# A change to a kernel

A Trainium2 kernel in Tile. Each change is traced through the code before it is run; then its result is given, and at the end why.

## The inputs

The reference program's inputs, by name, type and shape:

~~~text
L0_attn_x: float32 [2, 1024, 256]
L0_attn_Wq: float32 [256, 256]
L0_attn_Wk: float32 [256, 256]
L0_attn_Wv: float32 [256, 256]
L0_attn_Wp: float32 [256, 256]
L0_attn_bp: float32 [256]
L0_ffn_W_fc: float32 [1024, 256]
L0_ffn_W_proj: float32 [256, 1024]
L1_attn_wq_a: float32 [192, 256]
L1_attn_q_a_ln_w: float32 [192]
L1_attn_wq_b: float32 [3072, 192]
L1_attn_wkv_a: float32 [128, 256]
L1_attn_kv_a_ln_w: float32 [64]
L1_attn_wkv_b: float32 [4096, 64]
L1_attn_wo: float32 [256, 2048]
L1_ffn_w1: float32 [704, 256]
L1_ffn_w2: float32 [704, 256]
L1_ffn_w3: float32 [256, 704]
~~~

## The kernel

This version passes the check below. Parts that the changes do not touch are left out, as marked.

~~~python
from contextlib import ExitStack
import concourse.bass as bass
import concourse.tile as tile
from concourse import mybir
from concourse._compat import with_exitstack
from concourse.masks import make_identity
F32 = mybir.dt.float32
BF16 = mybir.dt.bfloat16
AF = mybir.ActivationFunctionType
ALU = mybir.AluOpType
AX = mybir.AxisListType
P = 128
B, S, E = 2, 1024, 256
NT = B * S // P
TB = S // P
KC = E // P
SC = 512
H0, D0 = 16, 16
HID0 = 1024
NH, NOPE, ROPE, VH = 16, 128, 64, 128
LQ, LKV = 192, 64
R2 = LQ - P
NPAIR = NH // 2
# ... lines 24 to 26 left out
QK_SCALE = (NOPE + ROPE) ** -0.5
MASKED = -3.0e38
@with_exitstack
def two_layers(ctx: ExitStack, tc: tile.TileContext, a: dict, out: bass.AP):
# ... lines 31 to 33 left out
    const = ctx.enter_context(tc.tile_pool(name="const", bufs=1))
    small = ctx.enter_context(tc.tile_pool(name="small", bufs=8))
    main = ctx.enter_context(tc.tile_pool(name="main", bufs=1))
    dram1 = ctx.enter_context(tc.tile_pool(name="dram1", bufs=1, space=bass.MemoryType.DRAM))
    x1 = dram1.tile([B * S, E], F32, tag="x1", name="x1")
    x1_d = x1.rearrange("(n p) e -> p n e", p=P)
    x_sb = main.tile([P, NT, E], F32, tag="x", name="x_sb")
    EVEN_ODD = [slice(b * TB + k, (b + 1) * TB, 2) for b in range(B) for k in range(2)]
    def load_x(b):
        for at in EVEN_ODD[2 * b : 2 * b + 2]:
            nc.sync.dma_start(x_sb[:, at, :], x_d[:, at, :])
    load_x(0)
    ident = const.tile([P, P], F32, tag="ident", name="ident")
    make_identity(nc, ident)
    maskz = const.tile([P, SC], BF16, tag="maskz", name="maskz")
# ... lines 49 to 53 left out
    ones = const.tile([P, P], F32, tag="ones", name="ones")
    nc.gpsimd.memset(ones, 1.0)
    eps = {}
    for key, v in (("ln", 1e-5), ("rms0", 1.1920929e-07), ("rms1", 1e-6)):
        eps[key] = const.tile([P, 1], F32, tag=f"eps_{key}", name=f"eps_{key}")
        nc.gpsimd.memset(eps[key], v)
    nc.scalar.activation(small.tile([P, 1], F32, tag="root", name="root"), eps["ln"], AF.Sqrt)
    turn = [0]
    def copy_out(dst, src, scale=None):
        turn[0] += 1
        if turn[0] % 2:
            if scale is None:
                nc.vector.tensor_copy(dst, src)
            else:
                nc.vector.tensor_scalar(dst, src, scale, None, ALU.mult)
        else:
            nc.scalar.activation(dst, src, AF.Copy, scale=1.0 if scale is None else scale)
    QP = NPAIR // 2
    steps = [(b, i, g) for b in range(B) for i in range(TB - 1, TB // 2 - 1, -1) for g in range(2)]
    ready = {}
    def ahead(n):
        b, i, g = steps[n]
        pool = att if n % 2 else main
        qc = pool.tile([P, 2, 2 * QP * P], F32, tag="qc", name="qc").rearrange(
            "p k (h r t) -> p k h r t", h=2, r=QP
        )
        known = (b, i) == steps[0][:2]
        ready[b, i, g] = [
            Query(b, t, g, k if known else None, qc[:, k]) for k, t in enumerate((i, TB - 1 - i))
        ]
        return ready[b, i, g]
    class Query:
        def __init__(self, b, i, g, at, qc):
            self.b, self.i, self.g = b, i, g
            if at is not None:
                self.trig = trig[:, 2 * at], trig[:, 2 * at + 1]
            else:
                self.trig = tuple(
                    att.tile([P, P], F32, tag=key, name=key, bufs=2) for key in ("cosq", "sinq")
                )
                for t, key in zip(self.trig, ("cosq", "sinq")):
                    nc.sync.dma_start(t, a[key][:, i * P : (i + 1) * P])
            self.qc = qc
        def project(self, t):
            b, g = self.b, self.g
            tok = slice(self.i * P, (self.i + 1) * P)
            self.pe, self.lat = t[:, 0], t[:, 1]
            for r in range(QP):
                for dst, lo in ((self.pe, 0), (self.lat, R2)):
                    nc.tensor.matmul(
                        dst[:, r * P : (r + 1) * P], folded["w2"][lo : lo + R2, QP * g + r, :],
                        qnT[b][lo : lo + R2, 1, tok], start=(r == 0), stop=False,
                        tile_position=(lo, 0), skip_group_check=True,
                    )
            for dst, w in ((self.pe, wpe), (self.lat, folded["wm"])):
                for r in range(QP):
                    nc.tensor.matmul(
                        dst[:, r * P : (r + 1) * P], w[:, QP * g + r, :], qnT[b][:, 0, tok],
                        start=False, stop=(r == QP - 1), skip_group_check=True,
                    )
        def latent(self):
            for hh in range(2):
                nc.scalar.copy(
                    self.qc[0:64, hh].rearrange("p r t -> p (r t)"),
                    self.lat[64 * hh : 64 * hh + 64],
                )
        def rotate(self, engines=(nc.gpsimd, nc.gpsimd, nc.gpsimd), room=None):
            one, even, odd = engines
            cos, sin = (t.unsqueeze(1).to_broadcast([P, QP, P]) for t in self.trig)
            t1, t2 = room or (
                att.tile([P, QP, P], F32, tag=key, name=key) for key in ("t1", "t2")
            )
            nc.scalar.copy(t1.rearrange("p r t -> p (r t)"), self.pe)
            self.latent()
            for lo, hi in ((0, 64), (64, 0)):
                nc.scalar.copy(t2[lo : lo + 64], t1[hi : hi + 64])
            one.tensor_tensor(t1, t1, cos, ALU.mult)
            one.tensor_tensor(t2, t2, sin, ALU.mult)
            for hh in range(2):
                for x in range(2):
                    at = 64 * x + 32 * hh
                    (even, odd)[x].tensor_tensor(
                        self.qc[64 + 32 * x : 96 + 32 * x, hh], t1[at : at + 32],
                        t2[at : at + 32], ALU.add,
                    )
    with ExitStack() as scope:
        l0 = scope.enter_context(tc.tile_pool(name="l0", bufs=1))
        l0t = scope.enter_context(tc.tile_pool(name="l0t", bufs=2))
        ps0 = scope.enter_context(tc.tile_pool(name="ps0", bufs=1, space=bass.MemoryType.PSUM))
        dram = scope.enter_context(tc.tile_pool(name="dram0", bufs=1, space=bass.MemoryType.DRAM))
        NG = 4 * B
        GC = 4 * D0
        def ps_pair():
            return ps0.tile([P, 2, SC], F32, tag="s", name="ps_s", bufs=2)
        def ps_bank():
            return ps0.tile([P, SC], F32, tag="m", name="ps_m", bufs=3)
        def keep_warm(n):
            pt = ps_bank()
            for k in range(n):
                nc.tensor.matmul(pt[:, :P], ones, ones, start=(k == 0), stop=(k == n - 1))
        def temp(name):
            return l0t.tile([P, SC], F32, tag="temp", name=name, bufs=6)
        wqkv = main.tile([P, 8 * E], F32, tag="wC", name="wqkv")
# ... lines 157 to 159 left out
        wfc = main.tile([P, KC, HID0], F32, tag="wA", name="wfc")
        wpr = main.tile([P, HID0 // P, E], F32, tag="wB", name="wpr")
        wp = l0.tile([P, KC, E], F32, tag="wp", name="wp")
        bp = l0.tile([P, E], F32, tag="bp", name="bp")
        def load_rest():
            for t, key in ((bp, "bp"), (wpr, "wpr"), (wp, "wp")):
                nc.sync.dma_start(t, a[key])
        half1 = l0.tile([P, P], BF16, tag="half1", name="half1")
# ... lines 168 to 170 left out
        both = l0.tile([P, 2, H0, GC], F32, tag="stage", name="stage")
# ... lines 172 to 174 left out
        both = main.tile([P, 2, TB, P], F32, tag="qc", name="nmx")
# ... lines 176 to 179 left out
        xnT = [main.tile([P, KC, S], F32, tag=f"xnT{b}", name=f"xnT0_{b}") for b in range(B)]
        mv = l0.tile([P, NT, 2], F32, tag="ln_mv", name="ln_mv")
        rstd = l0.tile([P, NT], F32, tag="ln_rstd", name="ln_rstd")
        def ln_stat(n):
            st = small.tile([P, 6], F32, tag="ln_st", name="ln_st")
            nc.vector.bn_stats(st, x_sb[:, n, :])
            nc.vector.bn_aggr(mv[:, n, :], st)
        def ln_root(at):
            nc.scalar.activation(rstd[:, at], mv[:, at, 1], AF.Sqrt, bias=eps["ln"])
        def ln_stats(at):
            for n in range(*at.indices(NT)):
                ln_stat(n)
            ln_root(at)
        def ln_rstd(at):
            nc.vector.reciprocal(rstd[:, at], rstd[:, at])
        def four(g):
            return slice(4 * g, 4 * g + 4)
        def ln_norm(n, step=1, engine=nc.vector, home=None):
            xn = temp("xn") if home else l0t.tile([P, SC], F32, tag="xn", name="xn", bufs=1)
            for k in range(2):
                t = n + k * step
                engine.tensor_scalar(
                    xn[:, k * E : (k + 1) * E], x_sb[:, t, :], mv[:, t, 0:1], rstd[:, t : t + 1],
                    ALU.subtract, ALU.mult,
                )
            return xn
        def ln_turn(xnT, n, xn, step=1):
            pt = ps_bank()
            for k in range(2):
                for kc in range(KC):
                    nc.tensor.transpose(
                        pt[:, (2 * kc + k) * P : (2 * kc + k + 1) * P],
                        xn[:, k * E + kc * P : k * E + (kc + 1) * P], ident,
                    )
            at = n % TB
            to = xnT[n // TB].rearrange("p c (n t) -> p c n t", t=P)[:, :, at : at + step + 1 : step, :]
            nc.scalar.copy(to, pt.rearrange("p (c n t) -> p c n t", c=KC, n=2))
        def ternary(w):
            t = {}
            def begin():
                t["ab"] = l0t.tile([P, SC], BF16, tag="q_ab", name="q_ab", bufs=1)
                nc.scalar.activation(t["ab"], w, AF.Abs)
                t["sg"] = l0t.tile([P, SC], BF16, tag="q_sg", name="q_sg", bufs=1)
                nc.scalar.activation(t["sg"], w, AF.Sign)
            def scale():
                tot = ps_bank()
                nc.tensor.matmul(tot, half1, t["ab"], start=True, stop=True)
                t["sc"] = l0t.tile([P, SC], BF16, tag="q_sc", name="q_sc", bufs=1)
                nc.vector.tensor_scalar(t["sc"], tot, 1.0 / 64, 1e-8, ALU.mult, ALU.max)
                nc.vector.tensor_tensor(t["sg"], t["sg"], t["sc"], ALU.mult)
            def choose():
                nc.vector.scalar_tensor_tensor(
                    t["ab"], t["sc"], 0.5 + 1.0 / 512, t["ab"], ALU.mult, ALU.is_lt
                )
            def put():
                th = temp("q_th")
                nc.vector.tensor_tensor(th, t["ab"], t["sg"], ALU.mult)
                nc.gpsimd.tensor_tensor(th, th, w, ALU.subtract)
                nc.gpsimd.tensor_tensor(w, w, th, ALU.add)
            return begin, scale, choose, put
        rows = {}
        def project(g, i, engine=nc.scalar):
            b, h4 = divmod(g, 4)
            pw = ps_bank()
            for m in range(2):
                for kc in range(KC):
                    nc.tensor.matmul(
                        pw[:, m * E : (m + 1) * E], wqkv[:, i, kc, m * P : (m + 1) * P],
                        xnT[b][:, kc, :].rearrange("p (c h t) -> p c h t", c=4, h=4)[:, :, h4, :],
                        start=(kc == 0), stop=(kc == KC - 1),
                    )
            proj = temp("proj")
            scale = 0.25 if i == 0 else 1.0
            if engine is nc.scalar:
                nc.scalar.activation(proj, pw, AF.Copy, scale=scale)
            else:
                nc.vector.tensor_scalar(proj, pw, scale, None, ALU.mult)
            rows[g, i] = dram.tile([2 * P, E], F32, tag=f"rows{g}{i}", name=f"rows{g}{i}")
            queue = nc.scalar if (g, i) == (0, 0) else nc.sync
            queue.dma_start(
                rows[g, i].rearrange("(m p) t -> p m t", p=P), proj.rearrange("p (m t) -> p m t", m=2)
            )
        heads, values = {}, {}
        def fetch(g, i):
            src = rows[g, i].rearrange("(j d) t -> d j t", d=D0)
            for c in range(4):
                nc.sync.dma_start(stage[i][32 * c : 32 * c + D0], src[:, :, GC * c : GC * (c + 1)])
        def permute(g, i):
            t = l0t.tile([P, S], F32, tag=f"head{i}", name=f"head{i}_{g}", bufs=1 if i == 2 else 3)
            to, fro = t.rearrange("p (t j) -> p t j", j=H0), stage[i].rearrange("p j t -> p t j")
            if g == 0 and i == 1:
                nc.vector.tensor_copy(to, fro)
            elif (g == 0 and i == 0) or (g == 1 and i == 1):
                nc.scalar.copy(to, fro)
            else:
                nc.gpsimd.tensor_copy(to, fro)
            heads[g, i] = t
        def gather(g, i):
            fetch(g, i)
            permute(g, i)
        def turn_values(g, half):
            if half == 0:
                values[g] = l0t.tile([P, TB, P], F32, tag="v", name=f"v_{g}")
            vT = heads[g, 2]
            pt = ps_bank()
            for j in range(4):
                nc.tensor.transpose(
                    pt[:, j * P : (j + 1) * P], vT[:, (4 * half + j) * P : (4 * half + j + 1) * P], ident
                )
            nc.scalar.copy(
                values[g][:, 4 * half : 4 * half + 4, :].rearrange("p j d -> p (j d)"), pt
            )
        def quad(t, c, rows=32):
            return t[32 * c : 32 * c + rows]
        MAXIMA = [(3, 0), (2, 0), (1, 0), (0, 0)] + [(i, 0) for i in range(4, 8)] + [
            (i, SC) for i in (7, 6, 5, 4)
        ]
        WEIGHTS = [(0, j) for j in range(4)] + [(1, j) for j in range(8)]
        WIDTH = [512, 384, 256, 128] + [512] * 4 + [512, 384, 256, 128]
        def maxima(g, n, pair):
            i, k0 = MAXIMA[n]
            w = WIDTH[n]
            k, q = heads[g, 1], heads[g, 0]
            tiles = []
            two = ps_pair() if g == 0 else None
            for c in pair:
                t = ps_bank() if g else two[:, c % 2, :]
                nc.tensor.matmul(
                    t[:, :w], quad(q, c, D0)[:, i * P : (i + 1) * P], quad(k, c, D0)[:, k0 : k0 + w],
                    start=True, stop=True, tile_position=(32 * c, 0),
                )
                tiles.append(t)
            def reduce():
                for c, t in zip(pair, tiles):
                    dst = nmx[g % 2][:, i, 32 * c + D0 : 32 * c + D0 + 1]
                    if k0 + w == (i + 1) * P:
                        junk = temp("junk")
                        nc.vector.tensor_tensor_reduce(
                            junk[:, :w], t[:, :w], maskz[:, SC - w :], -1.0, dst if k0 else 3.0e38,
                            ALU.add, ALU.min, dst,
                        )
                    else:
                        nc.vector.tensor_reduce(dst, t[:, :w], AX.X, ALU.max, negate=True)
            return reduce
        def finish(g, half):
            q = heads[g, 0][:, half * SC : (half + 1) * SC]
            pt = ps_bank()
            for i in range(4):
                nc.tensor.transpose(pt[:, i * P : (i + 1) * P], nmx[g % 2][:, 4 * half + i, :], ident)
            nc.vector.tensor_tensor(q, q, pt, ALU.add)
        held, box = {}, {}
        ctx_n = l0.tile([P, TB, E], F32, tag="ctx_n", name="ctx_n")
        def scores(g, n, pair):
            iq, j = WEIGHTS[n]
            k, q = heads[g, 1], heads[g, 0]
            w = WIDTH[n]
            at = (4 * iq + 4) * P - w
            if (g, n) not in held:
                held[g, n] = l0t.tile([P, 4, SC], F32, tag="p", name="p", bufs=3)
            p = held[g, n]
            t = ps_pair()
            for c in pair:
                nc.tensor.matmul(
                    t[:, c % 2, :w], quad(k, c, D0 + 1)[:, j * P : (j + 1) * P],
                    quad(q, c, D0 + 1)[:, at : at + w],
                    start=True, stop=True, tile_position=(32 * c, 0),
                )
            def weights():
                nc.scalar.activation(p[:, pair[0] : pair[0] + 2, :w], t[:, :, :w], AF.Exp)
                if j >= 4 * iq:
                    nc.gpsimd.affine_select(
                        out=p[:, pair[0] : pair[0] + 2, :P], in_=p[:, pair[0] : pair[0] + 2, :P],
                        compare_op=ALU.is_ge, fill=0.0, base=0,
                        pattern=[[0, 2], [1, P]], channel_multiplier=-1,
                    )
            return weights
        def product(g, n):
            iq, j = WEIGHTS[n]
            w = WIDTH[n]
            p = held[g, n]
            if j == 0:
                box["o"] = ps0.tile([P, SC], F32, tag="o", name="ps_o")
            for c in range(4):
                nc.tensor.matmul(
                    quad(box["o"], c)[:, SC - w :], values[g][:, j, 32 * c : 32 * c + 32], p[:, c, :w],
                    start=(j == 0), stop=(j == 4 * iq + 3), tile_position=(0, 32 * c),
                )
        def take(g, iq):
            box["oT", g, iq] = temp("oT")
            nc.scalar.copy(box["oT", g, iq], box["o"])
        def close(g, iq):
# ... lines 371 to 376 left out
            rinv = l0t.tile([P, 4, 4], F32, tag="rinv0", name="rinv0")
# ... lines 378 to 383 left out
        def project_out(b, i):
# ... lines 385 to 389 left out
            ctxT = l0t.tile([P, 2, P], F32, tag="ctxT", name="ctxT")
            nc.scalar.copy(ctxT.rearrange("p m t -> p (m t)"), pt[:, : 2 * P])
            def rest():
                po = ps_bank()
                for m in range(2):
                    nc.tensor.matmul(
                        po[:, :E], ctxT[:, m, :], wp[:, m, :], start=(m == 0), stop=(m == 1)
                    )
                xt = x_sb[:, b * TB + i, :]
                nc.vector.tensor_tensor(xt, xt, po[:, :E], ALU.add)
            return rest
        NH0 = HID0 // P
        def ffn(n):
            f = {}
            def up(hc):
                if hc == 0:
                    f["acc"] = l0t.tile([P, SC], F32, tag="acc", name="acc")
                if hc % 2 == 0:
                    f["h", hc // 2] = l0t.tile([P, 2, SC], F32, tag="four", name="hT", bufs=4)
# ... lines 409 to 419 left out
                if hc == 0:
                    nc.gpsimd.tensor_tensor(f["acc"], h, h, ALU.mult)
                else:
                    sq = temp("sq")
                    nc.scalar.activation(sq, h, AF.Square)
                    nc.gpsimd.tensor_tensor(f["acc"], f["acc"], sq, ALU.add)
            def stat():
                pr = ps_bank()
                for t in range(4):
                    nc.tensor.matmul(
                        pr[:, t : t + 1], f["acc"][:, t * P : (t + 1) * P], ones[:, 0:1],
                        start=True, stop=True,
                    )
                f["rn"] = small.tile([P, 4], F32, tag="rn", name="rn")
                nc.scalar.activation(f["rn"], pr[:, 0:4], AF.Sqrt, bias=eps["rms0"], scale=1.0 / HID0)
                nc.vector.reciprocal(f["rn"], f["rn"])
            def down(t, e):
                po = ps_bank()
                cols = slice(e * P, (e + 1) * P)
                for hc in range(NH0):
# ... lines 440 to 442 left out
                    )
                    if t + e == 0 and hc == 4:
                        stat()
                xt = x_sb[:, 4 * n + t, cols]
                nc.vector.scalar_tensor_tensor(
                    xt, po[:, :P], f["rn"][:, t : t + 1], xt, ALU.mult, ALU.add
                )
            return [lambda hc=hc: up(hc) for hc in range(NH0)] + [
# ... lines 451 to 458 left out
        ]:
            weight_steps.append(ternary(w))
        xnT1, w1t, st = [], {}, {}
        ssq = l0.tile([P, NT], F32, tag="ssq", name="ssq")
        ssk = l0.tile([P, NT], F32, tag="ssk", name="ssk")
        kT = main.tile([P, B * S], F32, tag="kT", name="kT")
        def load1(key):
            if key == "w1":
                w1t[key] = main.tile([P, 2048], F32, tag="wC", name=key)[
# ... lines 468 to 470 left out
            elif key == "w2":
                w1t[key] = l0.tile([P, KC, HID1P], F32, tag="w2", name=key)
                nc.sync.dma_start(w1t[key], a[key])
            elif key == "w3":
                t = l0.tile([P, 2048], F32, tag="stage", name=key)
                w1t[key] = t[:, : HC1 * E].rearrange("p (c e) -> p c e", c=HC1)
                nc.sync.dma_start(w1t[key], a[key])
            else:
                t = l0t.tile([P, S], F32, tag="head2", name="wa", bufs=1)
                w1t[key] = t[:, : KC * 320].rearrange("p (c e) -> p c e", c=KC)
                nc.sync.dma_start(w1t[key], a[key])
                for k, shape in (("lnq", [P, 2]), ("lnkv", [P, LKV])):
                    w1t[k] = l0.tile(shape, F32, tag=k, name=k)
                    nc.sync.dma_start(w1t[k], a[k])
                for k in ("cosk", "sink"):
                    w1t[k] = l0.tile([P, TB, 32], F32, tag=k, name=k)
                    nc.sync.dma_start(w1t[k], a[k])
        def ternary1(key):
            f = {}
            def part(k):
                w = w1t[key].rearrange("p c h -> p (c h)")
                return w[:, k * SC : (k + 1) * SC]
            def total(k):
                if k == 0:
                    f["tot"] = small.tile([P, 3], F32, tag="tot", name="tot")
                nc.vector.tensor_reduce(
                    f["tot"][:, k : k + 1], part(k), AX.X, ALU.add, apply_absolute_value=True
                )
            def threshold():
                pt = ps_bank()
                for k in range(3):
                    nc.tensor.matmul(
                        pt[:, 0:1], ones, f["tot"][:, k : k + 1], start=(k == 0), stop=(k == 2)
                    )
                f["th"] = small.tile([P, 2], F32, tag="th", name="th")
                for x, sign in enumerate((0.5, -0.5)):
                    nc.vector.tensor_scalar(
                        f["th"][:, x : x + 1], pt[:, 0:1], sign / (HID1 * E), sign * 1e-8,
                        ALU.mult, ALU.add,
                    )
            def below(k):
                f["neg", k] = l0t.tile(
                    [P, SC], BF16, tag=("q_ab", "q_sg", "q_sc")[k], name="neg", bufs=1
                )
                nc.gpsimd.tensor_scalar(f["neg", k], part(k), f["th"][:, 1:2], None, ALU.is_lt)
            def put(k):
                nc.vector.scalar_tensor_tensor(
                    part(k), part(k), f["th"][:, 0:1], f["neg", k], ALU.is_gt, ALU.subtract
                )
# ... lines 520 to 524 left out
        def ffn1(n):
            f = {}
            def up(hc, i):
                if i == 0 and hc % 2 == 0:
                    if n < 3 or hc == 0:
                        f[hc // 2] = l0t.tile([P, 2, SC], F32, tag="four", name="hid", bufs=4)
                    else:
                        if hc == 2:
                            f["two"] = l0t.tile([P, 4, SC], F32, tag="p", name="hid", bufs=3)
# ... lines 534 to 541 left out
                if i == 0:
                    f["sg"] = l0t.tile([P, SC], F32, tag="acc", name="sg")
                    nc.scalar.activation(f["sg"], pw, AF.Tanh, scale=0.5)
                else:
                    nc.vector.scalar_tensor_tensor(
                        f[hc // 2][:, hc % 2, :], f["sg"], 1.0, pw, ALU.add, ALU.mult
                    )
            def down(t, e):
                po = ps_bank()
                cols = slice(e * P, (e + 1) * P)
                for hc in range(HC1):
                    nc.tensor.matmul(
                        po[:, :P], f[hc // 2][:, hc % 2, t * P : (t + 1) * P],
                        w1t["w3"][:, hc, cols], start=(hc == 0), stop=(hc == HC1 - 1),
                    )
                xt = x_sb[:, 4 * n + t, cols]
                nc.vector.scalar_tensor_tensor(xt, po[:, :P], 0.5, xt, ALU.mult, ALU.add)
                if t == 3 and e == 1:
                    nc.sync.dma_start(x1_d[:, 4 * n : 4 * n + 4, :], x_sb[:, 4 * n : 4 * n + 4, :])
            return [lambda hc=hc, i=i: up(hc, i) for hc in range(HC1) for i in range(2)] + [
                lambda t=t, e=e: down(t, e) for t in range(4) for e in range(2)
            ]
        def down1(n):
            b = n // TB
            if n % TB == 0:
                st["qa", b] = l0t.tile([P, 4, SC], F32, tag="p", name="qa", bufs=3).rearrange(
                    "p c s -> p (c s)"
                ).rearrange("p (n r) -> p n r", n=TB)
                st["ckv", b] = l0t.tile([P, TB, P], F32, tag="v", name="ckv")
# ... lines 571 to 586 left out
        def norms1(b=0):
            at = slice(b * TB, (b + 1) * TB)
            for ss, width in ((ssq, LQ), (ssk, LKV)):
# ... lines 590 to 592 left out
                nc.vector.reciprocal(ss[:, at], ss[:, at])
            nc.vector.tensor_scalar(ssq[:, at], ssq[:, at], QK_SCALE, None, ALU.mult)
            for n in range(TB):
                qa = st["qa", b][:, n, :LQ]
                nc.gpsimd.tensor_scalar(
                    qa, qa, ssq[:, b * TB + n : b * TB + n + 1], None, ALU.mult
                )
            qa = st["qa", b]
            nc.gpsimd.tensor_copy(qa[:, :, LQ:], qa[:, :, P:LQ])
        def keys1(b):
            ckv = st["ckv", b]
            kv = main.tile([P, TB, LKV], F32, tag=f"kv{b}", name=f"kv{b}")
# ... lines 605 to 621 left out
            nc.gpsimd.tensor_tensor(ckv[:, :, LKV : LKV + 32], r[0], r[1], ALU.subtract)
            nc.gpsimd.tensor_tensor(ckv[:, :, LKV + 32 :], r[2], r[3], ALU.add)
        def turn_keys(b, n):
            pt = ps_bank()
            for k in range(4):
                nc.tensor.transpose(pt[:, k * P : (k + 1) * P], st["ckv", b][:, n + k, :], ident)
            copy_out(kT[:, b * S + n * P : b * S + (n + 4) * P], pt)
        qnT = {}
        def queries1(b, c, n):
            if b not in qnT:
                qnT[b] = main.tile([P, 2, S], F32, tag=f"xnT{b}", name=f"qnT{b}")
            pt = ps_bank()
            for k in range(4):
                qa = st["qa", b][:, n + k, :]
                nc.tensor.transpose(pt[:, k * P : (k + 1) * P], qa[:, c * P : (c + 1) * P], ident)
            nc.vector.tensor_scalar(
                qnT[b][:, c, n * P : (n + 4) * P], pt, w1t["lnq"][:, c : c + 1], None, ALU.mult
            )
        folded = {}
        def fold_load(p):
            if p == 0:
                wm = main.tile([P, 2, NPAIR, P], F32, tag="wA", name="wm")
                folded["wm"], folded["w2"] = wm[:, 0], wm[:, 1]
                nc.sync.dma_start(folded["w2"][:R2], a["wpe2"])
                folded["wvo"] = main.tile([P, NPAIR, E], F32, tag="wB", name="wvo")
                folded["wo"] = l0.tile([P, 4, 2, E], F32, tag="ctx_n", name="fold_wo")
            t0 = l0t.tile([P, S], F32, tag="head0", name="fold0", bufs=3)
# ... lines 649 to 676 left out
        with tc.manual_schedule():
# ... lines 678 to 682 left out
            for n in (0, 4):
                ln_turn(xnT, n, ln_norm(n, 2, home=temp), 2)
                keep_warm(3)
            ln_stats(odd)
# ... lines 687 to 707 left out
            permute(0, 0)
            turns.append(ln_norm(5, 2, nc.gpsimd))
            fill_up = fill[12:20]
            del fill[12:20]
            def up():
                fill_up.pop(0)()
            up()
            up()
            def root(n):
                ln_root(slice(n, n + 3, 2))
            def norm(n):
                ln_rstd(slice(n, n + 3, 2))
                turns.append(ln_norm(n, 2, nc.gpsimd))
            def turn_norm(n):
                ln_turn(xnT, n, turns.pop(), 2)
            def exp_table():
                e = small.tile([P, 1], F32, tag="root", name="exp")
                nc.scalar.activation(e, eps["ln"], AF.Exp)
# ... lines 726 to 746 left out
            def deal(g, n, part, pieces):
                for k, f in enumerate(pieces):
                    at = 2 * (12 * g + n) + part + k
                    slots.setdefault((at // 24, at % 24 // 2, at % 2), []).append(f)
            def slot(g, n, part):
                for f in slots.pop((g, n, part), ()):
                    f()
# ... lines 754 to 766 left out
            deal(5, 2, 1, [lambda: ln_rstd(slice(0, TB))])
            rest = None
            for g in range(-1, NG + 1):
                this, nxt = 0 <= g < NG, g + 1 < NG
                for n in range(12 if g < NG else 2):
                    k = 12 * g + n - 2
                    if g == NG - 3 and n == 8:
                        fill += ffn1(0) + ffn1(1)
                    if g == -1:
                        for f in [maxima(0, n, pair) for pair in ((0, 1), (2, 3))]:
                            f()
                    elif nxt:
                        for part, (a_, b_) in enumerate((((0, 1), (2, 3)), ((2, 3), (0, 1)))):
                            after = [maxima(g + 1, n, a_), scores(g, n, b_)]
                            for f in after:
                                f()
                            if k >= 0 and part == 0:
                                product(k // 12, k % 12)
                            if part == 0:
                                slot(g, n, 0)
                    else:
                        if this:
                            after = [scores(g, n, pair) for pair in ((2, 3), (0, 1))]
                            for f in after:
                                f()
                            if n % 3 == 0:
                                fill.pop(0)()
                        product(k // 12, k % 12)
                        slot(g, n, 0)
                    if k >= 0 and k % 12 in (3, 11):
                        take(k // 12, (k % 12) // 8)
                    if this:
                        fill.pop(0)()
                    if rest is not None:
                        rest()
                        rest = None
                    for f in first.get((g, n), ()):
                        f()
                    slot(g, n, 1)
                    if this and n in (4, 9):
                        t = 2 * g + (n == 9)
                        nc.gpsimd.tensor_tensor(x_sb[:, t, :], x_sb[:, t, :], bp, ALU.add)
                    if g + 2 < NG:
                        if this and n == 0:
                            fetch(g + 2, 1)
                            fetch(g + 2, 0)
                        if this and n in (2, 3):
                            permute(g + 2, 3 - n)
                        if n == (3 if this else 9):
                            fetch(g + 2, 2)
                        if n == 11:
                            permute(g + 2, 2)
                    if this and n == 1:
                        finish(g, 1)
                    if nxt and n == 6:
                        finish(g + 1, 0)
                    if nxt and n in (8, 10):
                        turn_values(g + 1, (n - 8) // 2)
                    if this and n == 6:
                        close(g, 0)
                    if 0 < g < NG and n == 2:
                        close(g - 1, 1)
                    if g == 4 and n in (3, 4, 5, 7, 8, 9, 10):
                        at = {3: 0, 4: 1, 5: 2, 7: 4, 8: 5, 9: 6, 10: 7}[n]
                        rest = project_out(0, at)
                        if n == 5:
                            rest()
                            rest = project_out(0, 3)
                    if g == 1 and n == 0:
                        load1("w1")
                        load1("w2")
                    if g == NG - 3:
                        if n == 3:
                            xnT1.append(main.tile([P, KC, S], F32, tag="xnT0", name="xnT1_0"))
# ... lines 841 to 844 left out
                    if g == NG - 2:
                        if n == 0:
                            load1("w3")
                        if n == 11:
                            load1("wa")
            assert not slots
            def pump():
                if fill:
                    fill.pop(0)()
            close(NG - 1, 1)
            side = [lambda n=n: down1(n) for n in range(TB)]
            for i in range(TB):
                f = project_out(B - 1, i)
                if rest is not None:
                    rest()
                rest = f
                if i < 6:
                    pump()
# ... lines 863 to 868 left out
                if i == 5:
                    ln_rstd(four(2))
                    xnT1.append(main.tile([P, KC, S], F32, tag="xnT1", name="xnT1_1"))
# ... lines 872 to 875 left out
                if i == 7:
                    ln_turn(xnT1, 10, xn)
            rest()
            ln_stat(NT - 1)
            ln_root(four(3))
# ... lines 881 to 900 left out
            while fill:
                k = len(fill)
                pump()
                for _ in range(-(-len(side) // k)):
                    side.pop(0)()
                if k == 17:
                    wpe = main.tile([P, 8 * E], F32, tag="wC", name="wpe")
# ... lines 908 to 910 left out
                    nc.sync.dma_start(wpe, a["wpe"])
                    for k_, i in enumerate((TB - 1, 0)):
                        for x_, key in enumerate(("cosq", "sinq")):
                            nc.sync.dma_start(
                                trig[:, 2 * k_ + x_], a[key][:, i * P : (i + 1) * P]
                            )
                    maskw = maskw.bitcast(BF16)
                    nc.gpsimd.memset(maskw[:, : S - P], 0.0)
                    nc.gpsimd.tensor_copy(maskw[:, S - P :], maskz[:, SC - P :])
                    def query(k):
                        q = ready[steps[0]][k]
                        q.project(ps_pair())
                        q.rotate(
                            room=[temp("t").rearrange("p (r t) -> p r t", r=QP) for _ in range(2)]
                        )
                    ahead(0)
# ... lines 927 to 930 left out
            vrep = main.tile([P, B * S // 32, LKV], F32, tag="x", name="vrep")
# ... lines 932 to 940 left out
    with ExitStack() as scope:
        att = scope.enter_context(tc.tile_pool(name="att1", bufs=1))
        ps = scope.enter_context(tc.tile_pool(name="ps1", bufs=1, space=bass.MemoryType.PSUM))
        NH2 = NH // 2
        NSB = 4 * (TB + 1)
        NCY = 4
        def pair(name):
            return ps.tile([P, 2, SC], F32, tag="s", name=f"ps_{name}", bufs=2)
        class Step:
            pass
        def new_step(b, i, g):
            s = Step()
            s.b, s.g = b, g
            s.blocks = (i, TB - 1 - i)
            s.nsb = 4 * (i + 1)
            s.pT = att.tile([P, NSB, NH2, 32], F32, tag="pT", name="pT", bufs=2)
            s.rsum = att.tile([P, 2, NH2], F32, tag="rsum", name="rsum", bufs=2)
            s.p, s.q = {}, ready[b, i, g]
            return s
        def scores(s, k, hs):
            w = P * (s.blocks[k] + 1)
            sc = pair("s").rearrange("p k c -> p (k c)")
            pp = att.tile([P, S], F32, tag="p", name="p", bufs=3)
            for j, h in enumerate(hs):
                for n0 in range(0, w, SC):
                    n1 = min(n0 + SC, w)
                    nc.tensor.matmul(
                        sc[:, j * SC + n0 : j * SC + n1], s.q[k].qc[:, h // QP, h % QP, :],
                        kT[:, s.b * S + n0 : s.b * S + n1], start=True, stop=True,
                    )
            for j, h in enumerate(hs):
                p = s.p[k, h] = pp[:, j * SC : j * SC + w]
                nmax = small.tile([P, 1], F32, tag="nmax", name="nmax")
                nc.vector.tensor_tensor_reduce(
                    p, sc[:, j * SC : j * SC + w], maskw[:, S - w :], -1.0, 3.0e38, ALU.add, ALU.min,
                    nmax,
                )
                nc.scalar.activation(
                    p, p, AF.Exp, bias=nmax, scale=-1.0, accum_out=s.rsum[:, k, h : h + 1]
                )
        def turn_over(s, k, h):
            at = slice(0, s.nsb) if k == 0 else slice(s.nsb, NSB)
            nc.vector.transpose(s.pT[:, at, h, :], s.p[k, h])
        def inverse(s):
            rinv = att.tile([P, 2, NH2], F32, tag="rinv", name="rinv", bufs=2)
            nc.vector.reciprocal(rinv, s.rsum)
            s.rb = att.tile([P, 2, QP, 2, 64], F32, tag="rb", name="rb")
            for k in range(2):
                nc.gpsimd.tensor_copy(
                    s.rb[:, k],
                    rinv[:, k].rearrange("p (h r) -> p r h", h=2).unsqueeze(3).to_broadcast(
                        [P, QP, 2, 64]
                    ),
                )
        def inverse_T(s, k, pr):
            for r in range(QP):
                nc.tensor.transpose(
                    pr[:, r * P : (r + 1) * P], s.rb[:, k, r].rearrange("p h d -> p (h d)"), ident
                )
            if k == 0:
                s.rT = att.tile([P, 2, SC], F32, tag="rT", name="rT")
            return lambda: nc.scalar.copy(s.rT[:, k], pr)
        def product(s, at):
            if at == 0:
                s.o = ps.tile([P, 4, SC], F32, tag="o", name="ps_o")
            k = int(at >= s.nsb)
            sb, n = (at, s.nsb) if k == 0 else (at - s.nsb, NSB - s.nsb)
            for hh in range(2):
                for c in range(4):
                    nc.tensor.matmul(
                        s.o[64 * hh : 64 * hh + 64, c, k * P : (k + 1) * P],
                        vrep[32 * c : 32 * c + 32, s.b * 32 + sb, :],
                        s.pT[32 * c : 32 * c + 32, at, QP * hh : QP * hh + QP, :],
                        start=(sb == 0), stop=(sb == n - 1), tile_position=(32 * c, 64 * hh),
                    )
        def normalize(s, k):
            if k == 0:
                s.xT = att.tile([P, 2, QP, P], F32, tag="xT", name="xT")
            nc.vector.tensor_tensor(
                s.xT[:, k].rearrange("p r (c y) -> p r c y", c=4),
                s.o[:, :, k * P : (k + 1) * P].rearrange("p c (r y) -> p r c y", r=QP),
                s.rT[:, k].rearrange("p (r c y) -> p r c y", r=QP, c=4), ALU.mult,
            )
        held = {}
        def fetch_x(s):
            if s.g == 0:
                held["x"] = att.tile([P, 2, E], F32, tag="xin", name="xin")
                for k, i in enumerate(s.blocks):
                    nc.sync.dma_start(held["x"][:, k], x1_d[:, s.b * TB + i, :])
        def output(s, k, po):
            for r in range(QP):
                nc.tensor.matmul(
                    po, s.xT[:, k, r, :], folded["wvo"][:, QP * s.g + r, :],
                    start=(r == 0), stop=(r == QP - 1),
                )
            x = held["x"][:, k]
            def add():
                nc.vector.tensor_tensor(x, x, po, ALU.add)
                if s.g == 1:
                    nc.sync.dma_start(out_d[:, s.b * TB + s.blocks[k], :], x)
            return add
        with tc.manual_schedule():
            prev, older = None, None
            def values(n0, n1):
                for sb in range(n0, n1):
                    product(prev, sb)
            for at in range(len(steps)):
                s = new_step(*steps[at])
                nxt = ahead(at + 1) if at + 1 < len(steps) else ()
                for c in range(NCY):
                    wide = [2 * c, 2 * c + 1]
                    share = (c * NSB // NCY, (c + 1) * NSB // NCY) if prev is not None else (0, 0)
                    if c == 0 and older is not None:
                        normalize(older, 0)
                        fetch_x(older)
                    scores(s, 0, wide[:1])
                    if c == 0:
                        if older is not None:
                            normalize(older, 1)
                        if prev is not None:
                            inverse(prev)
                        scores(s, 0, wide[1:])
                        scores(s, 1, wide)
                        values(*share)
                    else:
                        values(*share)
                        scores(s, 1, wide)
                        turn_over(s, 0, wide[0])
                        scores(s, 0, wide[1:])
                    k = c // 2
                    q, after = None, []
                    if c % 2 == 0:
                        if nxt:
                            q = nxt[k]
                            q.project(pair("t"))
                    elif prev is not None:
                        t = pair("t")
                        if older is not None:
                            after.append(output(older, k, t[:, 0, :E]))
                        after.append(inverse_T(prev, k, t[:, 1]))
                    if c == 0:
                        turn_over(s, 0, wide[0])
                        turn_over(s, 0, wide[1])
                        turn_over(s, 1, wide[0])
                        turn_over(s, 1, wide[1])
                    else:
                        turn_over(s, 1, wide[0])
                        turn_over(s, 1, wide[1])
                        for f in after:
                            f()
                        turn_over(s, 0, wide[1])
                    if q is not None:
                        q.rotate()
                older, prev = prev, s
            for k in range(2):
                normalize(older, k)
                if k == 0:
                    fetch_x(older)
            inverse(prev)
            mid = prev.nsb // 2
            values(0, mid)
            for k in range(2):
                t = pair("t")
                after = [output(older, k, t[:, 0, :E]), inverse_T(prev, k, t[:, 1])]
                for f in after:
                    f()
                if k == 0:
                    values(mid, prev.nsb)
            normalize(prev, 0)
            mid = (prev.nsb + NSB) // 2
            values(prev.nsb, mid)
            t = pair("t")
            output(prev, 0, t[:, 0, :E])()
            values(mid, NSB)
            normalize(prev, 1)
            t = pair("t")
            output(prev, 1, t[:, 0, :E])()
def _layout(i):
    import numpy as np
    i = {k: np.asarray(v) for k, v in i.items()}
    a = {"x": i["L0_attn_x"].reshape(B * S, E)}
    def rows_first(w):
        return w.reshape(-1, P, w.shape[1]).transpose(1, 0, 2)
    for key in ("q", "k", "v"):
        a[f"w{key}"] = rows_first(i[f"L0_attn_W{key}"].T)
    a["wp"] = rows_first(i["L0_attn_Wp"].T)
    a["bp"] = np.tile(i["L0_attn_bp"], (P, 1))
    a["wfc"] = rows_first(i["L0_ffn_W_fc"].T)
    a["wpr"] = rows_first(i["L0_ffn_W_proj"].T)
    a["wa"] = rows_first(np.concatenate([i["L1_attn_wq_a"], i["L1_attn_wkv_a"]]).T)
    wb = i["L1_attn_wq_b"].reshape(NH, NOPE + ROPE, LQ)
    a["wbn"] = wb[:, :NOPE].transpose(1, 0, 2)
    x = np.stack([wb[:, NOPE::2], wb[:, NOPE + 1 :: 2]], axis=1).reshape(NPAIR, 2, 2, 32, LQ)
    w = x.transpose(0, 2, 1, 3, 4).reshape(NPAIR * P, LQ).T
    a["wpe"], a["wpe2"] = w[:P].reshape(P, NPAIR, P), w[P:].reshape(LQ - P, NPAIR, P)
    wkv = i["L1_attn_wkv_b"].reshape(NH, NOPE + VH, LKV)
    a["wka"] = wkv[:, :NOPE].transpose(1, 0, 2)
    a["wva"] = wkv[:, VH:].transpose(1, 0, 2)
    a["wo"] = i["L1_attn_wo"].T.reshape(NH, VH, E).transpose(1, 0, 2)
    lnq = i["L1_attn_q_a_ln_w"]
    a["lnq"] = np.stack([lnq[:P], np.tile(lnq[P:], 2)], axis=1)
    a["lnkv"] = np.tile(i["L1_attn_kv_a_ln_w"], (P, 1))
    for key in ("w1", "w2"):
        w = i[f"L1_ffn_{key}"].T
        a[key] = rows_first(np.concatenate([w, np.zeros((E, HID1P - HID1), w.dtype)], axis=1))
    w = i["L1_ffn_w3"].T
    a["w3"] = rows_first(np.concatenate([w, np.zeros((HID1P - HID1, E), w.dtype)]))
    f32 = np.float32
    inv = f32(1.0) / np.power(f32(10000.0), np.arange(0, ROPE, 2, dtype=f32) / f32(ROPE))
    ang = np.arange(S, dtype=f32)[:, None] * inv[None, :].astype(f32)
    cos, sin = np.cos(ang).astype(f32), np.sin(ang).astype(f32)
    a["cosk"] = cos.reshape(TB, P, 32).transpose(1, 0, 2)
    a["sink"] = sin.reshape(TB, P, 32).transpose(1, 0, 2)
    a["cosq"] = np.concatenate([cos.T] * 4)
    a["sinq"] = np.concatenate([-sin.T] * 2 + [sin.T] * 2)
    return {k: np.ascontiguousarray(v) for k, v in a.items()}
def kernel(**inputs):
# ... lines 1158 to 1161 left out
    for name, v in _layout(inputs).items():
        arrays[f"in_{name}"] = v
        args[name] = nc.dram_tensor(
            f"in_{name}", v.shape, mybir.dt.from_np(v.dtype), kind="ExternalInput"
        ).ap()
    out = nc.dram_tensor("out", (B, S, E), F32, kind="ExternalOutput").ap()
# ... lines 1168 to 1172 left out
~~~

## The check

Each version is built for the chip and then run in the instruction-level simulator with its race detector on. The run must end, and the outputs must be finite and agree with the reference within bounds. A version can fail by a data race, a semaphore race, a deadlock, NaN or inf, wrong values, a read of memory that it has not written, or a refusal by the build. The simulator fills memory that was never written with NaN and refuses most reads of bytes that still belong to an earlier tile. Tile gives a tile its slot at its first write; tiles of one tag take their slots in the order in which the code first writes them, while other ready work may be reordered; a deadlock over slots is found when the kernel is built.

## Change 1, to the kernel above

~~~diff
--- before.py
+++ after.py
@@ -997,11 +997,11 @@
                 nc.tensor.transpose(
                     pr[:, r * P : (r + 1) * P], s.rb[:, k, r].rearrange("p h d -> p (h d)"), ident
                 )
-            if k == 0:
+            if not hasattr(s, "rT"):
                 s.rT = att.tile([P, 2, SC], F32, tag="rT", name="rT")
             return lambda: nc.scalar.copy(s.rT[:, k], pr)
         def product(s, at):
-            if at == 0:
+            if not hasattr(s, "o"):
                 s.o = ps.tile([P, 4, SC], F32, tag="o", name="ps_o")
             k = int(at >= s.nsb)
             sb, n = (at, s.nsb) if k == 0 else (at - s.nsb, NSB - s.nsb)
@@ -1014,7 +1014,7 @@
                         start=(sb == 0), stop=(sb == n - 1), tile_position=(32 * c, 64 * hh),
                     )
         def normalize(s, k):
-            if k == 0:
+            if not hasattr(s, "xT"):
                 s.xT = att.tile([P, 2, QP, P], F32, tag="xT", name="xT")
             nc.vector.tensor_tensor(
                 s.xT[:, k].rearrange("p r (c y) -> p r c y", c=4),
@@ -1022,18 +1022,19 @@
                 s.rT[:, k].rearrange("p (r c y) -> p r c y", r=QP, c=4), ALU.mult,
             )
         held = {}
-        def fetch_x(s):
+        def fetch_x(s, home=None):
             if s.g == 0:
-                held["x"] = att.tile([P, 2, E], F32, tag="xin", name="xin")
+                held["x"] = home or att.tile([P, 2, E], F32, tag="xin", name="xin")
                 for k, i in enumerate(s.blocks):
                     nc.sync.dma_start(held["x"][:, k], x1_d[:, s.b * TB + i, :])
+            s.x = held["x"]
         def output(s, k, po):
             for r in range(QP):
                 nc.tensor.matmul(
                     po, s.xT[:, k, r, :], folded["wvo"][:, QP * s.g + r, :],
                     start=(r == 0), stop=(r == QP - 1),
                 )
-            x = held["x"][:, k]
+            x = s.x[:, k]
             def add():
                 nc.vector.tensor_tensor(x, x, po, ALU.add)
                 if s.g == 1:
@@ -1047,23 +1048,32 @@
             for at in range(len(steps)):
                 s = new_step(*steps[at])
                 nxt = ahead(at + 1) if at + 1 < len(steps) else ()
+                end = at + 1 == len(steps)
                 for c in range(NCY):
                     wide = [2 * c, 2 * c + 1]
                     share = (c * NSB // NCY, (c + 1) * NSB // NCY) if prev is not None else (0, 0)
+                    narrow_last = c == 0 or 2 * s.blocks[1] + 2 == TB
                     if c == 0 and older is not None:
-                        normalize(older, 0)
+                        for k in range(2):
+                            normalize(older, k)
                         fetch_x(older)
                     scores(s, 0, wide[:1])
                     if c == 0:
-                        if older is not None:
-                            normalize(older, 1)
+                        scores(s, 0, wide[1:])
                         if prev is not None:
                             inverse(prev)
-                        scores(s, 0, wide[1:])
+                    values(*share)
+                    if end and c == NCY - 1:
+                        for k in range(2):
+                            normalize(prev, k)
+                    if narrow_last:
+                        if c > 0:
+                            scores(s, 0, wide[1:])
+                        turn_over(s, 0, wide[0])
+                        if c == 0:
+                            turn_over(s, 0, wide[1])
                         scores(s, 1, wide)
-                        values(*share)
                     else:
-                        values(*share)
                         scores(s, 1, wide)
                         turn_over(s, 0, wide[0])
                         scores(s, 0, wide[1:])
@@ -1073,48 +1083,47 @@
                         if nxt:
                             q = nxt[k]
                             q.project(pair("t"))
+                        elif c == 2:
+                            t = pair("t")
+                            after += [output(older, 1, t[:, 0, :E]), inverse_T(prev, 1, t[:, 1])]
+                            home = main.tile([P, 2, 2 * QP * P], F32, tag="qc", name="xin")
+                            fetch_x(prev, home[:, 0, : 2 * E].rearrange("p (k e) -> p k e", k=2))
+                    elif end and c == NCY - 1:
+                        t = pair("t")
+                        after.append(output(prev, 0, t[:, 0, :E]))
                     elif prev is not None:
                         t = pair("t")
                         if older is not None:
                             after.append(output(older, k, t[:, 0, :E]))
                         after.append(inverse_T(prev, k, t[:, 1]))
-                    if c == 0:
-                        turn_over(s, 0, wide[0])
-                        turn_over(s, 0, wide[1])
-                        turn_over(s, 1, wide[0])
-                        turn_over(s, 1, wide[1])
-                    else:
-                        turn_over(s, 1, wide[0])
-                        turn_over(s, 1, wide[1])
-                        for f in after:
-                            f()
-                        turn_over(s, 0, wide[1])
+                    rest = [(1, wide[0]), (1, wide[1])]
+                    if c > 0:
+                        rest.append((0, wide[1]))
+                    if narrow_last and not end:
+                        rest = rest[2:] + rest[:2]
+                    for k_, h in rest[:-1]:
+                        turn_over(s, k_, h)
+                    for f in after:
+                        f()
+                    turn_over(s, *rest[-1])
                     if q is not None:
                         q.rotate()
                 older, prev = prev, s
-            for k in range(2):
-                normalize(older, k)
-                if k == 0:
-                    fetch_x(older)
+            fetch_x(prev)
             inverse(prev)
-            mid = prev.nsb // 2
-            values(0, mid)
-            for k in range(2):
+            values(prev.nsb, NSB)
+            t = pair("t")
+            for k in (1, 0):
+                inverse_T(prev, k, t[:, k])()
+            t = pair("t")
+            add = output(older, 1, t[:, 0, :E])
+            normalize(prev, 1)
+            add()
+            values(0, prev.nsb)
+            normalize(prev, 0)
+            for k in (1, 0):
                 t = pair("t")
-                after = [output(older, k, t[:, 0, :E]), inverse_T(prev, k, t[:, 1])]
-                for f in after:
-                    f()
-                if k == 0:
-                    values(mid, prev.nsb)
-            normalize(prev, 0)
-            mid = (prev.nsb + NSB) // 2
-            values(prev.nsb, mid)
-            t = pair("t")
-            output(prev, 0, t[:, 0, :E])()
-            values(mid, NSB)
-            normalize(prev, 1)
-            t = pair("t")
-            output(prev, 1, t[:, 0, :E])()
+                output(prev, k, t[:, 0, :E])()
 def _layout(i):
     import numpy as np
     i = {k: np.asarray(v) for k, v in i.items()}
~~~

### Trace

**Step 1. Hunks.**
- `inverse_T`, `product`, `normalize`: the tests `k == 0` / `at == 0` become `not hasattr(s, ...)`. Tags rT, o, xT, one buffer each.
- `fetch_x`: optional `home`, and `s.x` is kept per step. `output` reads `s.x`. Tag xin.
- Loop head: `end`, `narrow_last`, both `normalize(older, k)` at c == 0, `values(*share)` moved, `normalize(prev, k)` at the end of the last step. Tags p, pT, o, PSUM "s".
- Side work: the last step gets a c == 2 branch, which puts `home` under `main` tag "qc", and a c == 3 branch with `output(prev, 0)`.
- Turn list `rest`.
- Tail: query block 1 first, then query block 0.

Numbers: 16 steps; step 15 is (b=1, i=4, g=1), step 14 is (1,4,0), step 13 is (1,5,1), step 12 is (1,5,0). NSB = 36, shares are 9 each.

**Step 2. First-use allocation.** Could a second tile be made, or a missing one be read? `Step` is an empty class, and `o`, `rT`, `xT` are set nowhere else, so each step makes each tile once. In the main loop `product` still starts at 0 and `inverse_T` at k=0. In the tail, `values(prev.nsb, NSB)` reaches `product(s, 20)` first, and `hasattr` makes `s.o` there. The old test would have failed; the new one serves.

**Step 3. Turn coverage.** Is every (k, h) turned exactly once, after its scores?
- c=0: scores (0,w0), (0,w1); turns (0,w0), (0,w1); scores (1,wide); `rest` is [(1,w0),(1,w1)], and `rest[2:] + rest[:2]` is the same list. Four turns.
- c>0, i=7, 6, 5: scores (0,w0), (1,wide), turn (0,w0), scores (0,w1), then (1,w0),(1,w1),(0,w1). Four.
- c>0, i=4: blocks[1]=3, 2*3+2=8, so `narrow_last`. Scores (0,w0), (0,w1), turn (0,w0), scores (1,wide); `rest` has the three others, rotated unless `end`. Four.

Every pT element that `product` reads is thus written.

**Step 4. Tag p, three buffers.** Each cycle takes three tiles, and all three are turned before the cycle ends. A first write in cycle c+1 therefore waits only on transposes already emitted. No slot cycle.

**Step 5. Tag pT, two buffers.** Step n's first `turn_over` takes the slot of step n-2. That tile's last reader is `values` at c=3 of step n-1, earlier in PE order. Moving `values` of c=0 ahead of `scores(s, 1, wide)` adds no reverse wait, since it reads step n-1's tile, fully turned.

**Step 6. Tag o, one buffer of four banks.** At c=0 both `normalize(older, ...)` come before `values(0, 9)`, the new tile's first write. Does rT exist for both halves? Its copies run in `after` at c=1 and c=3 of the previous step. For step 13 normalized at step 15, those are step 14's c=1 and c=3, k=0 and 1. In step 15, step 14's rT is written at c=1 (k=0) and c=2 (k=1), and `normalize(prev, k)` comes at c=3 after `values(27, 36)`. Complete. Step 15's o is then written in the tail after those reads.

**Step 7. Loop variable.** `for k in range(2)` overwrites k. Is a stale k used? `k = c // 2` follows before the side work, and `turn_over` uses `k_`. At step 15: c=1 has k=0, `output(older, 0)`, `inverse_T(prev, 0)`; c=2 uses the literal 1. Nothing is lost and nothing is doubled.

**Step 8. Tags rT, xT, rb.** One buffer each.
- rT of step 14 is first copied at step 15 c=1; step 13's was read at c=0. rT of step 15 is copied in the tail, after `normalize(14)`.
- xT of 14 is written at c=3, and `output(13, 1)` matmuls were issued at c=2. xT of 15 is first written by `normalize(prev, 1)` in the tail, after `output(older, 1, ...)` has issued its matmuls; the deferred `add()` reads x and po, not xT.
- rb of 15 is written in the tail; rb of 14 was last transposed at c=2.

All waits run backwards in emission order.

**Step 9. `home` under main "qc".** Does it overwrite live queries? `pool = att if n % 2 else main`, so step 14's qc is in main and step 15's in att. Step 14's scores, the last readers, were all emitted in step 14. The DMA comes at step 15 c=2, so it waits on finished work. Shape [P, 2, 1024] equals the tag's shape; `home[:, 0, :512]` gives [P, 2, 256], which matches `x1_d`'s rows and `xin`. Only those 512 columns are read. `home or ...` takes the truth value of an access pattern; the printed code has no other such use on a tile, and the Trainium skill does not say. A plain object is true, so this stays a small residual risk.

**Step 10. Which x is added to?** Step 12's fetch at step 14 c=0 sets xin; step 13's `fetch_x` at step 15 c=0 runs while held is still xin, so 13 keeps xin. At step 15 c=2, `output(older, 1)` takes 13's own `s.x` before `home` replaces held, and it would keep xin anyway. Step 14 gets `home` before `output(prev, 0)` at c=3. The tail's `fetch_x(prev)` has g=1 and only copies the reference. Sums: k=0 gets step 14 at c=3 and step 15 at the end; k=1 gets 14 by `add()` and 15 afterwards. The store follows only for g=1. All rows are right.

**Step 11. Accumulation order in the tail.** Query block 1 (columns 128 to 255 of each bank) runs first, at = 20..35, sb = 0..15, n = 16. Then block 0, sb = 0..19, starts in the same banks. The skill's PSUM page states that a first matmul clears bits over bank × quadrants but not data, so finished block 1 would survive, and it is normalized earlier still. Does the DVE read collide with the PE writes? `normalize(prev, 1)` precedes `values(0, prev.nsb)`, and same-bank pairs of two engines in one tensor are serialized by Tile. Row tiles c go to separate banks c, so those do not meet either.

**Step 12. PSUM "s", two buffers.** At c=0 the pairs go A (0,w0), B (0,w1), A (1,wide), B (`project`). Each score tile is read by its reduce at once; B's project tile is read by `rotate` before the next cycle's second pair. At step 15 c=2 and c=3, `after` drains t within the cycle. Tail: transposes pair (two copies emitted), `output(older, 1)` pair (`add` emitted), then two output pairs. Nothing claims a slot before its reader is emitted. Within t, output and transposes use different banks.

**Step 13. First steps.** Step 0: prev and older are None, share is (0, 0), the odd branches skip. Step 1: older is None, `inverse_T(0, k)` alone runs. `elif c == 2` is reached only with `nxt` empty, step 15, where older is step 13. No None is dereferenced.

**Step 14. Operands and space.** No new instruction kind appears: DMA into SBUF, DVE reading one PSUM tensor (o) with rT in SBUF, ACT copies from PSUM. No tag grows. Left-out lines are not touched by the change.

**Step 15. Weighing.** No fault was found. The riskiest access is the DMA into `home`, closed by `pool = att if n % 2 else main` with step 14's reads all earlier. Next is the reversed block order, closed by `normalize(prev, 1)` before `values(0, prev.nsb)`. The forecast is that the version passes, with the truth test of `home` as the remaining doubt.

Verdict before the run: it passes the check (chance of passing: 88 in 100).

### Result

The version passed the check. It also gave the right result on a Trainium2 chip.

## Why change 1 passed

A near version deadlocked:

~~~text
DeadlockException: Deadlock detected!
Tile xT_13575 (needed by I-13576, InstTensorTensor from kernel.py::1019) is waiting for a slot of tag 'xT' (without tag= or offset=, a tile's tag is its name) of pool 'att1' (bufs=1); all of that tag's slots are held by xT_13165.
Tile ps_t_13596 (needed by I-13597, InstMatmult from kernel.py::1033) is waiting for a slot of tag 's' of pool 'ps1' (bufs=2); all of that tag's slots are held by ps_s_13578, ps_s_13586.
If the tiles on a line above must be live at the same time, raise bufs= for their tag or give some of them another tag.
  line 1184, in kernel: with tile.TileContext(nc) as tc:
~~~

From that version to this one:

~~~diff
--- before.py
+++ after.py
@@ -1085,33 +1085,26 @@
                             q.project(pair("t"))
                         elif c == 2:
-                            after.append(inverse_T(prev, 1, pair("t")[:, 1]))
+                            t = pair("t")
+                            after += [output(older, 1, t[:, 0, :E]), inverse_T(prev, 1, t[:, 1])]
                             home = main.tile([P, 2, 2 * QP * P], F32, tag="qc", name="xin")
                             fetch_x(prev, home[:, 0, : 2 * E].rearrange("p (k e) -> p k e", k=2))
+                    elif end and c == NCY - 1:
+                        t = pair("t")
+                        after.append(output(prev, 0, t[:, 0, :E]))
                     elif prev is not None:
                         t = pair("t")
                         if older is not None:
                             after.append(output(older, k, t[:, 0, :E]))
-                        if not (end and k == 1):
-                            after.append(inverse_T(prev, k, t[:, 1]))
-                    if narrow_last and c > 0:
-                        turn_over(s, 0, wide[1])
-                    if end and c == NCY - 1:
-                        t = pair("t")
-                        after.append(output(prev, 0, t[:, 0, :E]))
-                    if narrow_last:
-                        order = ((1, wide[0]), (1, wide[1])) if c == 0 or end else ()
-                        for k_, h in order:
-                            turn_over(s, k_, h)
-                        for f in after:
-                            f()
-                        if not order:
-                            turn_over(s, 1, wide[0])
-                            turn_over(s, 1, wide[1])
-                    else:
-                        turn_over(s, 1, wide[0])
-                        turn_over(s, 1, wide[1])
-                        for f in after:
-                            f()
-                        turn_over(s, 0, wide[1])
+                        after.append(inverse_T(prev, k, t[:, 1]))
+                    rest = [(1, wide[0]), (1, wide[1])]
+                    if c > 0:
+                        rest.append((0, wide[1]))
+                    if narrow_last and not end:
+                        rest = rest[2:] + rest[:2]
+                    for k_, h in rest[:-1]:
+                        turn_over(s, k_, h)
+                    for f in after:
+                        f()
+                    turn_over(s, *rest[-1])
                     if q is not None:
                         q.rotate()
~~~

The change could most easily break at tag `xT` of pool `att1` (`bufs=1`). In the last step, cycle 3, `normalize(prev, k)` writes step 14's `xT` into the slot that step 13's tile held, so step 13's last readers, the matmuls of `output(older, 1, ...)`, must be issued first. The passing version issues them in cycle 2: `after += [output(older, 1, t[:, 0, :E]), inverse_T(prev, 1, t[:, 1])]`.

The near version's cycle 2 had only `after.append(inverse_T(prev, 1, pair("t")[:, 1]))`. Its `output(older, k, t[:, 0, :E])` came in cycle 3, after that normalize and two score pairs. The message fits: `xT_13575`, for an InstTensorTensor, waits on `xT_13165`, likely step 13's. `ps_t_13596`, for an InstMatmult, likely that output's first, waits on tag `s`, held by `ps_s_13578` and `ps_s_13586`, likely the pairs of `scores(s, 0, wide[1:])` and `scores(s, 1, wide)`. Their DVE reduces stand behind the blocked normalize, which closes the cycle.

The deciding rule, from the message and the emission order under `tc.manual_schedule()`: a slot's last reader must not stand behind work that waits for that slot.

The trace in hindsight. The forecast was right. Step 8 decided it: "xT of 14 is written at c=3, and `output(13, 1)` matmuls were issued at c=2", which is the difference from the near version. Step 12 closes the other half, tag `s`. Recounted: blocks (4, 3) give nsb = 20 and 16 sub-blocks for block 1; shares are 9; `2 * QP * P` is 1024; step 14's query tile lies in `main`. 

Step 9 left a guess open, the truth test in `home or att.tile(...)`; the run settles it, since the build and the values passed. Step 11's reversed block order is likewise borne out by the right result on the chip. No step rested on left-out lines.

To carry over. When a normalize is moved earlier into a single-buffer tag under a manual schedule, check that the last matmul reading the old tile is issued before it, and that this matmul's PSUM slot does not wait on reduces queued behind the normalize.
